# A change to a kernel

A Trainium2 kernel in Tile for eight cores. Each change is traced through the code before it is run; then its result is given, and at the end why.

## The reference

~~~python
import numpy as np
import jax
import jax.numpy as jnp
def _softmax(x, axis=-1):
    return jax.nn.softmax(x, axis=axis)
def _gelu(x):
    return jax.nn.gelu(x, approximate=True)
def _silu(x):
    return jax.nn.silu(x)
def _sigmoid(x):
    return jax.nn.sigmoid(x)
def _layernorm(x, axis=-1, eps=1e-05):
    m = jnp.mean(x, axis=axis, keepdims=True)
    v = jnp.var(x, axis=axis, keepdims=True)
    return (x - m) / jnp.sqrt(v + eps)
def _scatter_add(tgt, idx, src, axis=0):
    return tgt.at[idx].add(src)
def _segment_sum(src, seg, n):
    return jax.ops.segment_sum(src, seg, n)
kernel_name = 'mk_xattn_seq_d1_seqx_r8_c16d22'
def setup_float32(seed: int=0):
    np.random.seed(seed)
    _w = jnp.asarray
    def _rec_inputs():
        import jax
        import jax.numpy as jnp
        _rk = jax.random.key(0)
        x = -0.0002928 + 1 * jax.random.normal(jax.random.fold_in(_rk, 1), (128, 64, 128), jnp.float32)
        _lenS = 64 - jax.random.randint(jax.random.fold_in(_rk, 7), (128,), 0, max(1, 64 // 4) + 1, jnp.int32)
        _lenS2 = 64 - jax.random.randint(jax.random.fold_in(_rk, 8), (128,), 0, max(1, 64 // 4) + 1, jnp.int32)
        _ctx_1024P = jax.random.normal(jax.random.fold_in(_rk, 11), (128, 16, 128), jnp.float32)
        _ctx_1024c = jax.random.dirichlet(jax.random.fold_in(_rk, 511), 0.3 * jnp.ones((16,), jnp.float32), (128, 64))
        _ctx_1024t = jnp.einsum('bsk,bkd->bsd', _ctx_1024c, _ctx_1024P)
        _ctx_1024t = _ctx_1024t * jax.lax.rsqrt(jnp.mean(jnp.square(_ctx_1024t)) + 1e-12) * 0.953939
        ctx_1024 = -1.39393e-06 + 0.999914 * (_ctx_1024t + 0.3 * jax.random.normal(jax.random.fold_in(_rk, 611), (128, 64, 128), jnp.float32))
        _validS = jnp.arange(64)[None, :] < _lenS[:, None]
        _validS2 = jnp.arange(64)[None, :] < _lenS2[:, None]
        _causal = jnp.tril(jnp.ones((64, 64), dtype=bool))
        mask_BxS2_ff1 = jnp.where(jnp.ones((128, 64), dtype=bool), 1.0, 0.0).astype(jnp.float32)
        return (x, ctx_1024, mask_BxS2_ff1)
    x, ctx_1024, mask_BxS2_ff1 = _rec_inputs()
    def _L0_xattn_setup():
        import jax, jax.numpy as jnp
        import numpy as np
        B, SEG, MEM, MODEL, H, D = (8, 64, 64, 128, 16, 64)
        TOT = SEG + MEM
        W_SCALE = 0.03
        key = jax.random.key(0)
        ks = jax.random.split(key, 10)
        return {'x': jax.random.normal(ks[0], (B, SEG, MODEL), jnp.float32), 'mem': jax.random.normal(ks[1], (B, MEM, MODEL), jnp.float32), 'att_mask': jnp.ones((B, SEG), jnp.float32), 'w_q': jax.random.normal(ks[2], (MODEL, H * D), jnp.float32) * W_SCALE, 'w_k': jax.random.normal(ks[3], (MODEL, H * D), jnp.float32) * W_SCALE, 'w_v': jax.random.normal(ks[4], (MODEL, H * D), jnp.float32) * W_SCALE, 'w_r': jax.random.normal(ks[5], (MODEL, H * D), jnp.float32) * W_SCALE, 'mlp_w': jax.random.normal(ks[6], (H * D, MODEL), jnp.float32) * W_SCALE, 'u1': jax.random.normal(ks[7], (1, H, 1, D), jnp.float32), 'u2': jax.random.normal(ks[8], (1, H, 1, D), jnp.float32), 'R': jax.random.normal(ks[9], (TOT, MODEL), jnp.float32), 'ln_gamma': jnp.ones((MODEL,), jnp.float32), 'ln_beta': jnp.zeros((MODEL,), jnp.float32)}
    _L0_xattn_all = _L0_xattn_setup()
    _L0_xattn_in = {k: v for k, v in _L0_xattn_all.items() if k in ('w_q', 'w_k', 'w_v', 'w_r', 'mlp_w', 'u1', 'u2', 'R', 'ln_gamma', 'ln_beta')}
    del _L0_xattn_all
    return {'x': x, 'ctx_1024': ctx_1024, 'mask_BxS2_ff1': mask_BxS2_ff1, 'L0_xattn_w_q': _L0_xattn_in['w_q'], 'L0_xattn_w_k': _L0_xattn_in['w_k'], 'L0_xattn_w_v': _L0_xattn_in['w_v'], 'L0_xattn_w_r': _L0_xattn_in['w_r'], 'L0_xattn_mlp_w': _L0_xattn_in['mlp_w'], 'L0_xattn_u1': _L0_xattn_in['u1'], 'L0_xattn_u2': _L0_xattn_in['u2'], 'L0_xattn_R': _L0_xattn_in['R'], 'L0_xattn_ln_gamma': _L0_xattn_in['ln_gamma'], 'L0_xattn_ln_beta': _L0_xattn_in['ln_beta']}
def reference_float32(x, ctx_1024, mask_BxS2_ff1, L0_xattn_w_q, L0_xattn_w_k, L0_xattn_w_v, L0_xattn_w_r, L0_xattn_mlp_w, L0_xattn_u1, L0_xattn_u2, L0_xattn_R, L0_xattn_ln_gamma, L0_xattn_ln_beta):
    import jax
    import jax.numpy as jnp
    def _L0_xattn_ref(x, mem, att_mask, w_q, w_k, w_v, w_r, mlp_w, u1, u2, R, ln_gamma, ln_beta):
        import jax, jax.numpy as jnp
        import numpy as np
        B, SEG, MEM, MODEL, H, D = (8, 64, 64, 128, 16, 64)
        TOT = SEG + MEM
        W_SCALE = 0.03
        h = jnp.concatenate([mem, x], axis=1)
        b, seg_len, model = x.shape
        total = h.shape[1]
        mem_len = total - seg_len
        nh, d = (u1.shape[1], u1.shape[3])
        q = (x @ w_q).reshape(b, nh, seg_len, d)
        k = (h @ w_k).reshape(b, nh, total, d)
        v = (h @ w_v).reshape(b, nh, total, d)
        r = (R[-total:] @ w_r).reshape(1, nh, total, d)
        ac = jnp.einsum('bhid,bhjd->bhij', q + u1, k)
        bd = jnp.einsum('bhid,bhjd->bhij', q + u2, r)
        i_idx = jnp.arange(seg_len)[:, None]
        j_idx = jnp.arange(total)[None, :]
        shift_idx = (j_idx - i_idx + seg_len - 1) % total
        bd = bd[:, :, i_idx, shift_idx]
        s = ac + bd
        causal = j_idx - i_idx <= mem_len
        s = jnp.where(causal, s, 0.0) / d ** 0.5
        s = jnp.where(s == 0.0, -jnp.inf, s)
        p = jax.nn.softmax(s, axis=-1)
        p = p * att_mask[:, None, :, None]
        att = (p @ v).reshape(b, seg_len, nh * d)
        out = att @ mlp_w
        y = out + x
        mu = jnp.mean(y, axis=-1, keepdims=True)
        var = jnp.mean((y - mu) ** 2, axis=-1, keepdims=True)
        return (y - mu) / jnp.sqrt(var + 1e-05) * ln_gamma + ln_beta
    x = _L0_xattn_ref(x, ctx_1024, mask_BxS2_ff1, L0_xattn_w_q, L0_xattn_w_k, L0_xattn_w_v, L0_xattn_w_r, L0_xattn_mlp_w, L0_xattn_u1, L0_xattn_u2, L0_xattn_R, L0_xattn_ln_gamma, L0_xattn_ln_beta)
    return x
_drawn_inputs = setup_float32
def setup_float32(seed=0):
    import zlib
    import numpy as np
    out = dict(_drawn_inputs(seed))
    spreads = {'L0_xattn_ln_gamma': (1.0, 0.2), 'L0_xattn_ln_beta': (0.0, 0.1)}
    factors = {'L0_xattn_w_q': 8.0,
     'L0_xattn_w_k': 3.731,
     'L0_xattn_w_r': 4.312,
     'L0_xattn_u1': 3.956,
     'L0_xattn_u2': 4.707,
     'L0_xattn_R': 4.326}
    for name, (base, spread) in spreads.items():
        noise = np.random.default_rng([zlib.crc32(name.encode()), seed]).standard_normal(out[name].shape)
        drawn = base * np.exp(spread * noise) if base else spread * noise
        out[name] = jnp.asarray(drawn.astype(out[name].dtype))
    for name, factor in factors.items():
        out[name] = (out[name] * factor).astype(out[name].dtype)
    return out
def setup_inputs():
    return {k: jnp.asarray(v).astype(jnp.bfloat16) for k, v in setup_float32(0).items()}
def reference(**inputs):
    out = reference_float32(**{k: v.astype(jnp.float32) for k, v in inputs.items()})
    return jax.tree.map(lambda v: v.astype(jnp.bfloat16), out)
~~~

## The kernel

This version passes the check below.

~~~python
from concourse import mybir, bass
F32 = mybir.dt.float32
BF = mybir.dt.bfloat16
ALU = mybir.AluOpType
ACTF = mybir.ActivationFunctionType
AX = mybir.AxisListType
def input_shard_spec():
    return {"ctx_1024": (None, ("core_a", "core_b", "hbm"), None)}
def kernel(tc, ins, outs):
    nc = tc.nc
    out = outs[0]
    x = ins["x"]
    ctx = ins["ctx_1024"]
    maskin = ins["mask_BxS2_ff1"]
    R = ins["L0_xattn_R"]
    u1 = ins["L0_xattn_u1"]
    u2 = ins["L0_xattn_u2"]
    pid = nc.sync.partition_id()
    with (
        tc.tile_pool(name="const", bufs=1) as cp,
        tc.tile_pool(name="stage", bufs=1) as stg,
        tc.tile_pool(name="kv", bufs=2) as kvp,
        tc.tile_pool(name="work", bufs=2) as wk,
        tc.tile_pool(name="psS", bufs=2, space=bass.MemoryType.PSUM) as psS,
        tc.tile_pool(name="psM", bufs=4, space=bass.MemoryType.PSUM) as psM,
    ):
        xq = cp.tile([128, 8, 128], BF, name="xq")
        cx = cp.tile([128, 8, 128], BF, name="cx")
        xk = cp.tile([128, 8, 128], BF, name="xk")
        wq = cp.tile([128, 1024], BF, name="wq")
        wkk = cp.tile([128, 1024], BF, name="wkk")
        wv = cp.tile([128, 1024], BF, name="wv")
        wr = cp.tile([128, 1024], BF, name="wr")
        rr = cp.tile([16, 128], BF, name="rr")
        ur = cp.tile([4, 64], BF, name="ur")
        mw = cp.tile([128, 16, 128], BF, name="mw")
        mp = cp.tile([128, 2, 64], BF, name="mp")
        gb = cp.tile([128, 2, 128], BF, name="gb")
        xr = cp.tile([128, 2, 4, 128], BF, name="xr")
        nc.sync.dma_start(out=cx[:], in_=ctx[:, :, :])
        nc.scalar.dma_start(out=wkk[:], in_=ins["L0_xattn_w_k"][:, :])
        nc.scalar.dma_start(out=wq[:], in_=ins["L0_xattn_w_q"][:, :])
        nc.scalar.dma_start(out=wr[:], in_=ins["L0_xattn_w_r"][:, :])
        nc.sync.dma_start(out=xq[:, 0:4, :], in_=x[:, bass.ds(pid * 4, 4), :])
        for hh in range(2):
            nc.sync.dma_start(out=rr[8 * hh:8 * hh + 8, :], in_=R[bass.ds(pid * 8 + 64 * hh, 8), :])
        for k, u in enumerate((u1, u2)):
            for hh in range(2):
                nc.sync.dma_start(out=ur[2 * k + hh:2 * k + hh + 1, :], in_=u[0, bass.ds(pid + 8 * hh, 1), 0, :])
        nc.scalar.dma_start(out=wv[:], in_=ins["L0_xattn_w_v"][:, :])
        nc.sync.dma_start(out=xq[:, 4:8, :], in_=x[:, bass.ds(pid * 4 + 32, 4), :])
        nc.sync.dma_start(out=xk[:], in_=x[:, bass.ds(pid * 8, 8), :])
        def late_loads():
            for k in range(2):
                nc.sync.dma_start(out=mp[:, k], in_=maskin[:, :])
            for half in range(2):
                nc.sync.dma_start(out=mw[64 * half:64 * half + 64], in_=ins["L0_xattn_mlp_w"].rearrange("(c d) m -> d c m", d=64))
            nc.sync.dma_start(out=gb[:, 0, :], in_=ins["L0_xattn_ln_gamma"][None, :].to_broadcast([128, 128]))
            nc.sync.dma_start(out=gb[:, 1, :], in_=ins["L0_xattn_ln_beta"][None, :].to_broadcast([128, 128]))
            for hh in range(2):
                for g in range(4):
                    nc.sync.dma_start(out=xr[:, hh, g, :], in_=x[32 * g:32 * g + 32, bass.ds(pid * 4 + 32 * hh, 4), :])
        idn = cp.tile([128, 128], BF, name="idn")
        nc.gpsimd.memset(idn[:], 0.0)
        nc.gpsimd.affine_select(out=idn[:], in_=idn[:], pattern=[[-1, 128]], base=0, channel_multiplier=1,
                                compare_op=ALU.not_equal, fill=1.0)
        prm = cp.tile([128, 128], BF, name="prm")
        for t in range(2):
            nc.vector.tensor_copy(
                prm[:, 64 * t:64 * t + 64].rearrange("p (r b s) -> p r s b", r=2, s=2),
                idn[:].rearrange("p (r s t b) -> p t r s b", r=2, s=2, t=2)[:, t])
        pac = cp.tile([128, 128], BF, name="pac")
        nc.vector.tensor_copy(pac[:].rearrange("p (t c a) -> p t a c", t=2, a=4),
                              idn[:].rearrange("p (t a c) -> p t a c", t=2, a=4))
        idf = cp.tile([128, 128], F32, name="idf")
        one1 = cp.tile([128, 1], F32, name="one1")
        nc.vector.memset(one1[:], 1.0)
        wrm = cp.tile([128, 512], BF, name="wrm")
        nc.vector.memset(wrm[:], 0.0)
        ones = cp.tile([32, 128], F32, name="ones")
        nc.vector.memset(ones[:], -0.125 / 32.0)
        RW = cp.tile([128, 2, 192], BF, name="RW")
        nc.vector.memset(RW[:], 0.0)
        vts = [kvp.tile([128, 64, 160], BF, name="vt") for _ in range(2)]
        for vt in vts:
            nc.gpsimd.memset(vt[:, :, 15:16], 1.0)
            nc.gpsimd.memset(vt[:, :, 95:96], 1.0)
        def warm(n):
            pw = psM.tile([128, 512], F32, name="m")
            for _ in range(n):
                nc.tensor.matmul(pw[:], idn[:], wrm[:], start=True, stop=True)
        def transpose(src, t0, n, name):
            dst = cp.tile([128, n, 128], BF, name=name)
            pt = psM.tile([128, 1024], BF, name="m")
            for t in range(n):
                nc.tensor.transpose(pt[:, t * 128:(t + 1) * 128], src[:, t0 + t, :], prm[:])
            h = n // 2
            nc.vector.tensor_copy(dst[:, 0:h].rearrange("p t b -> p (t b)"), pt[:, 0:h * 128])
            nc.scalar.activation(dst[:, h:n].rearrange("p t b -> p (t b)"), pt[:, h * 128:n * 128], ACTF.Copy)
            return dst
        uf = cp.tile([128, 4], F32, name="uf")
        du = cp.tile([128, 2], F32, name="du")
        nb = cp.tile([128, 2], F32, name="nb")
        eps = cp.tile([128, 2], F32, name="eps")
        nc.vector.memset(eps[:, 0:1], 1e-5)
        def u_cols():
            pt = psM.tile([128, 512], F32, name="m")
            for half in range(2):
                nc.tensor.matmul(pt[64 * half:64 * half + 64, 0:4], ur[:], idn[0:4, 0:4], start=True, stop=True)
            nc.vector.tensor_copy(uf[:], pt[:, 0:4])
            nc.vector.tensor_tensor(du[:], uf[:, 2:4], uf[:, 0:2], ALU.subtract)
        def r_proj():
            rT = cp.tile([128, 16], BF, name="rT")
            pt = psM.tile([128, 1024], BF, name="m")
            nc.tensor.transpose(pt[:, 0:16], rr[:], idn[0:16, 0:16])
            nc.vector.tensor_copy(rT[:], pt[:, 0:16])
            pr = psM.tile([128, 512], F32, name="m")
            for c in range(16):
                for half in range(2):
                    nc.tensor.matmul(pr[64 * half:64 * half + 64, c * 16:(c + 1) * 16], wr[:, c * 64:(c + 1) * 64], rT[:],
                                     start=True, stop=True)
            for hh in range(2):
                nc.vector.tensor_copy(
                    RW[:, hh, 0:128].rearrange("p (t c) -> p t c", c=16),
                    pr[:, 0:256].rearrange("p (c h t) -> p h t c", c=16, h=2)[:, hh])
        def center(hh, q2):
            c8 = wk.tile([32, 8], F32, name="c8")
            for h in range(2):
                pc = psM.tile([128, 512], F32, name="m")
                pcv = pc[0:32].rearrange("p (n j) -> p n j", n=4)
                for n in range(4):
                    i = 8 * (4 * h + n) + 3
                    nc.tensor.matmul(pcv[:, n, :], q2[0:64, i, 0:32], RW[0:64, hh, 63 - i:191 - i], start=True, stop=True)
                nc.vector.tensor_reduce(c8[:, 4 * h:4 * h + 4], pcv, axis=AX.X, op=ALU.max)
            cw = wk.tile([32, 2], F32, name="cw")
            nc.vector.tensor_reduce(cw[:, 0:1], c8[:], axis=AX.X, op=ALU.max)
            nc.vector.tensor_reduce(cw[:, 1:2], c8[:], axis=AX.X, op=ALU.min)
            nc.vector.tensor_scalar(cw[:, 1:2], cw[:, 1:2], 0.22, None, op0=ALU.mult)
            nc.vector.scalar_tensor_tensor(cw[:, 0:1], cw[:, 0:1], 0.78, cw[:, 1:2], op0=ALU.mult, op1=ALU.add)
            return cw
        def center_b(hh, cw):
            pb = psM.tile([128, 512], F32, name="m")
            nc.tensor.matmul(pb[:, 0:1], ones[:], cw[:, 0:1], start=True, stop=True)
            nc.vector.tensor_copy(nb[:, hh:hh + 1], pb[:, 0:1])
        mT = cp.tile([128, 64], F32, name="mT")
        def mask_t():
            pt = psM.tile([128, 1024], BF, name="m")
            nc.tensor.transpose(pt[:, 0:128], mp[:].rearrange("p k i -> p (k i)"), prm[:])
            nc.vector.tensor_copy(mT[0:64, :], pt[0:64, 0:64])
            nc.vector.tensor_copy(mT[64:128, :], pt[64:128, 64:128])
        load = {"a": 0.0, "d": 0.0}
        def evac(dst, src):
            if load["d"] + 0.598 < load["a"] + 0.478:
                load["d"] += 0.598
                nc.vector.tensor_copy(dst, src)
            else:
                load["a"] += 0.478
                nc.scalar.activation(dst, src, ACTF.Copy)
        def q_units(hh, xT, q1, q2, half=None):
            nk, nb_ = (2, 64) if half is None else (4, 32)
            b0 = 32 * (half or 0)
            def unit(u):
                p = psM.tile([128, 512], F32, name="m")
                w = 4 * nb_
                for k in range(nk):
                    c = u * nk + k
                    for bset in range(2):
                        nc.tensor.matmul(p[64 * bset:64 * bset + 64, k * w:(k + 1) * w], wq[:, c * 64:(c + 1) * 64],
                                         xT[:, 0:4, 64 * bset + b0:64 * bset + b0 + nb_], start=True, stop=True)
                qa = q1[:, :, b0:b0 + nb_].rearrange("p (a c) b -> p c a b", c=16)[:, nk * u:nk * u + nk]
                qb = q2[:, :, b0:b0 + nb_].rearrange("p (a c) b -> p c a b", c=16)[:, nk * u:nk * u + nk]
                load["a"] += 0.571
                load["d"] += 0.33
                nc.scalar.activation(qa, p[:].rearrange("p (c a b) -> p c a b", c=nk, a=4), ACTF.Identity,
                                     bias=uf[:, hh:hh + 1])
                nc.vector.tensor_scalar(qb, qa, du[:, hh:hh + 1], None, op0=ALU.add)
            return [lambda u=u: unit(u) for u in range(16 // nk)]
        def kv_units(w, hT, dst, half=None):
            nk, nb_ = (1, 64) if half is None else (2, 32)
            b0 = 32 * (half or 0)
            def unit(u):
                p = psM.tile([128, 512], F32, name="m")
                n = 8 * nb_
                for k in range(nk):
                    c = u * nk + k
                    for bset in range(2):
                        nc.tensor.matmul(p[64 * bset:64 * bset + 64, k * n:(k + 1) * n], w[:, c * 64:(c + 1) * 64],
                                         hT[:, :, 64 * bset + b0:64 * bset + b0 + nb_], start=True, stop=True)
                evac(dst[:, b0:b0 + nb_].rearrange("p b (t c) -> p c t b", c=16)[:, nk * u:nk * u + nk],
                     p[:].rearrange("p (c t b) -> p c t b", c=nk, t=8))
            return [lambda u=u: unit(u) for u in range(16 // nk)]
        def v_turn(vs, vt):
            vv = vt[:].rearrange("p b (s e) -> p s b e", s=2)
            for h in range(2):
                for bset in range(2):
                    nc.sync.dma_start_transpose(
                        vv[:, bset, 32 * h:32 * h + 32, 16:80],
                        vs[64 * bset:64 * bset + 64, 32 * h:32 * h + 32].rearrange("p b j -> p (b j)"))
        def scores(hh, g, ih, q1, q2, kt, P, mid=None):
            S = score_mms(hh, g, ih, q1, q2, kt, mid)
            load["a"] += 1.0
            nc.scalar.activation(P[:, :, :, ih * 32:(ih + 1) * 32], S[:], ACTF.Exp, bias=nb[:, hh:hh + 1], scale=0.125)
        def score_mms(hh, g, ih, q1, q2, kt, mid=None):
            S = psS.tile([128, 2, 16, 32], F32, name="S")
            for il in range(32):
                i = ih * 32 + il
                for bset in range(2):
                    nc.tensor.matmul(S[:, bset, :, il], RW[64 * bset:64 * bset + 64, hh, 63 - i:191 - i],
                                     q2[64 * bset:64 * bset + 64, i, g * 16:(g + 1) * 16],
                                     start=(il == 0), stop=False, skip_group_check=True)
            if mid:
                mid()
            for b in range(16):
                for bset in range(2):
                    nc.tensor.matmul(S[:, bset, b, :], kt[64 * bset:64 * bset + 64, g * 16 + b, :],
                                     q1[64 * bset:64 * bset + 64, ih * 32:(ih + 1) * 32, g * 16 + b],
                                     start=False, stop=(b == 15), skip_group_check=True)
            return S
        def causal(P, i0=0, n=64):
            pm = P[64:128, :, :, i0:i0 + n].rearrange("p s b i -> p (s b) i")
            nc.gpsimd.affine_select(out=pm, in_=pm, pattern=[[0, 32], [1, n]], base=i0,
                                    channel_multiplier=-1, compare_op=ALU.is_ge, fill=0.0)
        recs = cp.tile([128, 2, 64], F32, name="recs")
        recm = cp.tile([128, 2, 64], F32, name="recm")
        def pv(hh, b0, n, Ps, vt, att):
            O = psM.tile([128, 7, 65], F32, name="m")
            for k in range(n):
                b = b0 + k
                P = Ps[b // 16]
                for bset in range(2):
                    nc.tensor.matmul(O[64 * bset:64 * bset + 64, k, :], P[:, bset, b % 16, :],
                                     vt[:, b, 80 * bset + 15:80 * bset + 80], start=True, stop=True)
            load["d"] += 0.7
            rs = recs[:, hh, b0:b0 + n]
            rm = recm[:, hh, b0:b0 + n]
            nc.vector.reciprocal(rs, O[:, 0:n, 0])
            nc.vector.tensor_tensor(rm, rs, mT[:, b0:b0 + n], ALU.mult)
            nc.vector.tensor_tensor(att[:, b0 % 32:b0 % 32 + n, :], O[:, 0:n, 1:65], rm[:, :, None].to_broadcast([128, n, 64]), ALU.mult)
        Z = cp.tile([128, 8, 128], BF, name="Z")
        def round_t(hh, rd, halves=(0, 1)):
            if 0 in halves:
                hd[hh]["AT"] = wk.tile([128, 16, 2, 16, 4], BF, name="AT")
            AT = hd[hh]["AT"]
            ga = hd[hh]["att"][rd][:].rearrange("p (b s) d -> p b (s d)", s=2)
            for h2 in halves:
                pa = psM.tile([128, 1024], BF, name="m")
                for k in range(8):
                    nc.tensor.transpose(pa[:, k * 128:(k + 1) * 128], ga[:, h2 * 8 + k], pac[:])
                load["d"] += 0.6
                nc.vector.tensor_copy(AT[:, :, :, h2 * 8:(h2 + 1) * 8, :],
                                      pa[:].rearrange("p (b t c a) -> p c t b a", b=8, t=2, c=16))
        def round_p(hh, rd, last=None):
            AT = hd[hh]["AT"]
            pq = [psM.tile([128, 512], F32, name="m") for _ in range(2)]
            for c in range(16):
                for s in range(2):
                    st = AT[64 * s:64 * s + 64, c].rearrange("p t b a -> p (t b a)")
                    nc.tensor.matmul(pq[s][:, 0:128], st, mw[64 * s:64 * s + 64, c, :],
                                     start=(c == 0), stop=(c == 15))
            load["d"] += 2.0
            y = wk.tile([128, 2, 128], F32, name="y")
            st6 = wk.tile([128, 2, 6], F32, name="st6")
            mv = wk.tile([128, 2, 2], F32, name="mv")
            for s in range(2):
                nc.vector.tensor_tensor(y[:, s], pq[s][:, 0:128], xr[:, hh, rd * 2 + s, :], ALU.add)
                nc.vector.bn_stats(st6[:, s], y[:, s])
            for s in range(2):
                nc.vector.bn_aggr(mv[:, s], st6[:, s])
            z = Z[:, hh * 4 + rd * 2:hh * 4 + rd * 2 + 2, :]
            if last or (last is None and (hh, rd) == (1, 1)):
                rstd = wk.tile([128, 2], F32, name="rv")
                nc.scalar.activation(rstd[:], mv[:, :, 1], ACTF.Sqrt, bias=eps[:, 0:1])
                for s in range(2):
                    nc.vector.scalar_tensor_tensor(y[:, s], y[:, s], mv[:, s, 0:1], gb[:, 0, :],
                                                   op0=ALU.subtract, op1=ALU.mult)
                nc.vector.reciprocal(rstd[:], rstd[:])
                for s in range(2):
                    nc.vector.scalar_tensor_tensor(z[:, s], y[:, s], rstd[:, s:s + 1], gb[:, 1, :],
                                                   op0=ALU.mult, op1=ALU.add)
            else:
                rstd = rsqrt(mv[:, :, 1])
                for s in range(2):
                    nc.vector.tensor_scalar(y[:, s], y[:, s], mv[:, s, 0:1], rstd[:, s:s + 1], op0=ALU.subtract, op1=ALU.mult)
                nc.gpsimd.tensor_tensor(y[:], y[:], gb[:, 0:1, :].to_broadcast([128, 2, 128]), ALU.mult)
                nc.gpsimd.tensor_tensor(z, y[:], gb[:, 1:2, :].to_broadcast([128, 2, 128]), ALU.add)
            sendq.append((hh, rd))
        sendq = []
        def flush(flags=False):
            for hh, rd in sendq:
                send(hh, rd, flags)
            del sendq[:]
        def rsqrt(var):
            v = wk.tile([128, 2], F32, name="rv")
            r0 = wk.tile([128, 2], F32, name="r0")
            t0 = wk.tile([128, 2], F32, name="t0")
            nc.vector.tensor_scalar(v[:], var, 1e-5, None, op0=ALU.add)
            I32 = mybir.dt.int32
            nc.vector.tensor_scalar(t0[:].bitcast(I32), v[:].bitcast(I32), 1, None, op0=ALU.logical_shift_right)
            nc.vector.tensor_scalar(r0[:].bitcast(I32), t0[:].bitcast(I32), -1.0, float(0x5f3759df), op0=ALU.mult, op1=ALU.add)
            for k in range(2):
                nc.vector.tensor_tensor(t0[:], r0[:], r0[:], ALU.mult)
                nc.vector.scalar_tensor_tensor(t0[:], t0[:], -0.5, v[:], op0=ALU.mult, op1=ALU.mult)
                nc.vector.scalar_tensor_tensor(r0[:], t0[:], 1.5, r0[:], op0=ALU.add, op1=ALU.mult)
            return r0
        EVD = nc.dram_tensor("evd", [2, 128, 8, 4, 128], BF)
        scr = cp.tile([128, 2], BF, name="scr")
        sends = []
        flg = cp.tile([128, 8, 2], BF, name="flg")
        okf = cp.tile([128, 2], BF, name="okf")
        def check():
            r = recs[:].rearrange("p h b -> p (h b)")
            k0 = wk.tile([128, 128], F32, name="k0")
            k1 = wk.tile([128, 1], F32, name="k1")
            nc.vector.tensor_scalar(k0[:], r, 1e-36, None, op0=ALU.is_ge)
            nc.vector.scalar_tensor_tensor(k0[:], r, 1e34, k0[:], op0=ALU.is_le, op1=ALU.mult)
            nc.vector.tensor_reduce(k1[:], k0[:], axis=AX.X, op=ALU.min)
            nc.vector.tensor_copy(okf[:], k1[:].to_broadcast([128, 2]))
        def any_bad():
            k1 = wk.tile([128, 1], F32, name="k1")
            k2 = wk.tile([128, 1], F32, name="k2")
            ki = wk.tile([1, 1], mybir.dt.int32, name="ki")
            nc.vector.tensor_reduce(k1[:], flg[:], axis=AX.XY, op=ALU.min)
            nc.vector.tensor_scalar(k2[:], k1[:], -1.0, 1.0, op0=ALU.mult, op1=ALU.add)
            pf = psM.tile([128, 512], F32, name="m")
            nc.tensor.matmul(pf[0:1, 0:1], k2[:], one1[:], start=True, stop=True)
            nc.vector.tensor_copy(ki[:], pf[0:1, 0:1])
            return nc.values_load(ki[0:1, 0:1], min_val=0, max_val=128)
        def exact_p(hh, g, ih, S, P):
            E = stg.tile([128, 2, 16, 32], F32, name="vs")
            nc.scalar.activation(E[:], S[:], ACTF.Copy)
            em = E[64:128].rearrange("p s b i -> p (s b) i")
            nc.gpsimd.affine_select(out=em, in_=em, pattern=[[0, 32], [1, 32]], base=32 * ih,
                                    channel_multiplier=-1, compare_op=ALU.is_ge, fill=-1e30)
            for bset in range(2):
                pe = psM.tile([128, 512], F32, name="m")
                pb = psM.tile([128, 1024], BF, name="m")
                for k in range(4):
                    nc.tensor.transpose(pe[:, k * 128:(k + 1) * 128],
                                        E[:, bset, 4 * k:4 * k + 4, :].rearrange("p b i -> p (b i)"), idf[:])
                mx = wk.tile([128, 4], F32, name="mx")
                nc.vector.tensor_reduce(mx[:], pe[:].rearrange("p (k j) -> p k j", k=4), axis=AX.X, op=ALU.max)
                nc.vector.tensor_scalar(mx[:], mx[:], -0.125, None, op0=ALU.mult)
                et = wk.tile([128, 4, 128], BF, name="et", bufs=1)
                for k in range(4):
                    nc.scalar.activation(et[:, k], pe[:, k * 128:(k + 1) * 128], ACTF.Exp, bias=mx[:, k:k + 1], scale=0.125)
                for k in range(4):
                    nc.tensor.transpose(pb[:, k * 128:(k + 1) * 128], et[:, k], idn[:])
                nc.vector.tensor_copy(P[:, bset, :, 32 * ih:32 * ih + 32],
                                      pb[:, 0:512].rearrange("p (b i) -> p b i", i=32))
        def exact():
            nc.gpsimd.memset(idf[:], 0.0)
            nc.gpsimd.affine_select(out=idf[:], in_=idf[:], pattern=[[-1, 128]], base=0, channel_multiplier=1,
                                    compare_op=ALU.not_equal, fill=1.0)
            for hh in range(2):
                d = hd[hh]
                for g in range(4):
                    P = d["P"][g] = wk.tile([128, 2, 16, 64], BF, name="P", bufs=4)
                    for ih in range(2):
                        S = score_mms(hh, g, ih, d["q1"], d["q2"], d["kt"])
                        exact_p(hh, g, ih, S, P)
                    group_pv(hh, g)
                    if g % 2:
                        round_t(hh, g // 2)
                        round_p(hh, g // 2, last=False)
                        flush()
        def send(hh, rd, flags=False):
            ev = EVD[hh]
            so = [ev[64 * rd:64 * rd + 64]]
            if not sends:
                nc.gpsimd.tensor_copy(scr[:], vts[1][:, 63, 79:160:80])
                so.append(scr[:])
            sends.append(1)
            if flags:
                so.append(flg[:])
            with tc.collective(replica_groups=[list(range(8))], shared_outs=so, sems=1) as cc:
                (recv,) = cc.sems
                inc = 0
                if flags:
                    inc += cc.remote_dma_broadcast_einops(flg[:], okf[:], remote_sem=recv, repeat="R p f -> S p R f")
                for s in range(2):
                    inc += cc.remote_dma_broadcast_einops(ev[64 * rd + 32 * s:64 * rd + 32 * s + 32], Z[:, hh * 4 + rd * 2 + s, :],
                                                   remote_sem=recv, repeat="R (b a) m -> S b R a m", sizes={"a": 4})
                cc.wait_inc(recv, inc, acquire=[ev[64 * rd:64 * rd + 64]] + ([flg[:]] if flags else []))
            nc.sync.dma_start(out=out[64 * rd:64 * rd + 64, 32 * hh:32 * hh + 32, :],
                              in_=ev[64 * rd:64 * rd + 64].rearrange("b r a m -> b (r a) m"))
        fills = []
        def fill(n):
            def f(_):
                for _ in range(min(n, len(fills))):
                    fills.pop(0)()
            return f
        hd = []
        for hh in range(2):
            hd.append(dict(
                q1=kvp.tile([128, 64, 64], BF, name="q1"), q2=kvp.tile([128, 64, 64], BF, name="q2"),
                kt=kvp.tile([128, 64, 128], BF, name="kt"), vt=vts[hh],
                att={}, P={}))
        def group_scores(hh, g, n):
            d = hd[hh]
            P = wk.tile([128, 2, 16, 64], BF, name="P", bufs=4)
            d["P"][g] = P
            for ih in range(2):
                scores(hh, g, ih, d["q1"], d["q2"], d["kt"], P, fill(n))
            causal(P)
        def group_pv(hh, g):
            d = hd[hh]
            b0 = 16 * g
            if g % 2 == 0:
                d["att"][g // 2] = wk.tile([128, 32, 64], BF, name="att")
            for n in (6, 5, 5):
                pv(hh, b0, n, d["P"], d["vt"], d["att"][g // 2])
                b0 += n
        def chunks(l, n):
            for f in l[:n]:
                f()
            del l[:n]
        def slot(hh, s, mid=None):
            g, ih = s // 2, s % 2
            d = hd[hh]
            if ih == 0:
                d["P"][g] = wk.tile([128, 2, 16, 64], BF, name="P", bufs=4)
            scores(hh, g, ih, d["q1"], d["q2"], d["kt"], d["P"][g], mid)
            if (hh, g) == (1, 3):
                causal(d["P"][g], 32 * ih, 32)
            elif ih == 1:
                causal(d["P"][g])
        def run():
            warm(8)
            q1, q2, kt = hd[0]["q1"], hd[0]["q2"], hd[0]["kt"]
            cxT = transpose(cx, 0, 8, "cxT")
            ka = kv_units(wkk, cxT, kt, 0)
            chunks(ka, 4)
            xqT = transpose(xq, 0, 4, "xqT")
            u_cols()
            chunks(ka, 2)
            r_proj()
            chunks(q_units(0, xqT, q1, q2, 0), 4)
            chunks(ka, 1)
            cw = center(0, q2)
            chunks(ka, 1)
            late_loads()
            vs0 = stg.tile([128, 64, 128], BF, name="vs")
            v0 = kv_units(wv, cxT, vs0)
            qb = q_units(0, xqT, q1, q2, 1)
            kb = kv_units(wkk, cxT, kt, 1)
            slot(0, 0, lambda: center_b(0, cw))
            chunks(v0, 6)
            slot(0, 1)
            chunks(v0, 6)
            slot(0, 2)
            chunks(v0, 4)
            v_turn(vs0, vts[0])
            xqT1 = transpose(xq, 4, 4, "xqT1")
            chunks(qb, 3)
            slot(0, 3)
            chunks(qb, 1)
            xkT = transpose(xk, 0, 8, "xkT")
            chunks(kb, 8)
            qu = q_units(1, xqT1, hd[1]["q1"], hd[1]["q2"])
            ku = kv_units(wkk, xkT, hd[1]["kt"])
            slot(0, 4)
            chunks(qu, 3)
            mask_t()
            group_pv(0, 0)
            chunks(qu, 2)
            slot(0, 5)
            chunks(qu, 3)
            group_pv(0, 1)
            chunks(ku, 3)
            cw1 = center(1, hd[1]["q2"])
            slot(0, 6)
            round_t(0, 0)
            chunks(ku, 6)
            center_b(1, cw1)
            slot(0, 7)
            round_p(0, 0)
            chunks(ku, 7)
            vs1 = stg.tile([128, 64, 128], BF, name="vs")
            v1 = kv_units(wv, xkT, vs1)
            slot(1, 0)
            chunks(v1, 3)
            group_pv(0, 2)
            chunks(v1, 2)
            slot(1, 1)
            chunks(v1, 6)
            group_pv(0, 3)
            slot(1, 2)
            chunks(v1, 5)
            v_turn(vs1, vts[1])
            round_t(0, 1)
            flush()
            slot(1, 3)
            round_p(0, 1)
            flush()
            slot(1, 4)
            slot(1, 5)
            group_pv(1, 0)
            slot(1, 6)
            group_pv(1, 1)
            slot(1, 7)
            round_t(1, 0)
            group_pv(1, 2)
            round_p(1, 0)
            flush()
            nc.scalar.activation(eps[:, 1:2], hd[1]["P"][3][:, 0, 0, 63:64], ACTF.Sqrt)
            round_t(1, 1, (0,))
            group_pv(1, 3)
            round_t(1, 1, (1,))
            check()
            round_p(1, 1)
            flush(True)
        if True:
            run()
        bad = any_bad()
        with tc.If(bad > 0, preferred_fallthrough_block=False):
            exact()
~~~

## The check

Each version is built for the chip and then run in the instruction-level simulator with its race detector on. The run must end, and the outputs must be finite and agree with the reference within bounds. A version can fail by a data race, a semaphore race, a deadlock, NaN or inf, wrong values, a read of memory that it has not written, or a refusal by the build. The simulator fills memory that was never written with NaN and refuses most reads of bytes that still belong to an earlier tile. Tile gives a tile its slot at its first write; tiles of one tag take their slots in the order in which the code first writes them, while other ready work may be reordered; a deadlock over slots is found when the kernel is built. The race detector takes semaphore waits and drains, with what follows from them, as order. Queue order serves between TensorE's matmuls and transposes, except in the row-tile case below; on another engine it does not order a compute instruction's write after an earlier compute instruction's read, whatever the distance. It also counts as data races, when nothing orders them, two engines on one PSUM bank and 32-partition quadrant, reads included; two matmuls from different row tiles of one tiling mode into one bank and quadrant; and two Pool instructions in which different Q7 cores both read or both write the same 16 partitions, the cores being counted from each operand's start partition. A wait on an engine's compute instruction covers its earlier compute instructions. Most reads of SBUF or PSUM bytes last written under another tensor's name are refused, padding included.

## Change 1, to the kernel above

~~~diff
--- before.py
+++ after.py
@@ -199,7 +199,7 @@
         def scores(hh, g, ih, q1, q2, kt, P, mid=None):
             S = score_mms(hh, g, ih, q1, q2, kt, mid)
             load["a"] += 1.0
-            nc.scalar.activation(P[:, :, :, ih * 32:(ih + 1) * 32], S[:], ACTF.Exp, bias=nb[:, hh:hh + 1], scale=0.125)
+            nc.scalar.activation(P[:, :, :, ih * 32:(ih + 1) * 32], S[:], ACTF.Exp, bias=0.0, scale=0.125)
         def score_mms(hh, g, ih, q1, q2, kt, mid=None):
             S = psS.tile([128, 2, 16, 32], F32, name="S")
             for il in range(32):
@@ -311,7 +311,7 @@
             r = recs[:].rearrange("p h b -> p (h b)")
             k0 = wk.tile([128, 128], F32, name="k0")
             k1 = wk.tile([128, 1], F32, name="k1")
-            nc.vector.tensor_scalar(k0[:], r, 1e-36, None, op0=ALU.is_ge)
+            nc.vector.tensor_scalar(k0[:], r, 1e30, None, op0=ALU.is_ge)
             nc.vector.scalar_tensor_tensor(k0[:], r, 1e34, k0[:], op0=ALU.is_le, op1=ALU.mult)
             nc.vector.tensor_reduce(k1[:], k0[:], axis=AX.X, op=ALU.min)
             nc.vector.tensor_copy(okf[:], k1[:].to_broadcast([128, 2]))
~~~

### Trace

1. The diff, hunk by hunk.
 - Hunk 1: in `scores`, the Exp that fills `P[:, :, :, ih*32:(ih+1)*32]` from the PSUM tile `S` loses `bias=nb[:, hh:hh+1]` and takes `bias=0.0`. Scale, shapes and tags are unchanged.
 - Hunk 2: in `check`, the lower bound on `recs` rises from 1e-36 to 1e30. The upper bound 1e34 and tiles `k0`, `k1`, `okf` are unchanged.

2. Hunk 1, legality and order. The Trainium skill's ScalarE page lets scale and bias be immediates or per-partition operands, so 0.0 is legal. `nb` is still written by `center_b`, now with no reader. The dropped edge was nb to Exp; the Exp still waits on the matmuls into `S` through `S[:]`. Slot (0,0) passes `center_b` as `mid`, and its `pb` is a rotating psM tile read by `nb`'s copy, so that slot is still released. No lost order remains.

3. Hunk 1, range. Does exp(s/8) stay finite without the centre? Drawn sizes: `w_q` has std 0.03*8 = 0.24, so q has about 0.24*sqrt(128) = 2.7. `u2` has about 4.7, so q+u2 is about 5.4. R has about 4.33 and `w_r` 0.129, so r is about 4.33*0.129*11.3 = 6.3. Then bd is about 5.4*6.3*8 = 273, and ac about 4.8*1.27*8 = 49. So s/8 has a spread of about 35. fp32 exp overflows above 88.7, about 2.5 spreads; each core holds 2*128*64*128 scores. Overflow in many entries is close to certain; the BF tile `P` has fp32's exponent range and does not save them.

4. Where the inf goes. The masked half is filled by `affine_select`, but the unmasked inf stays. In `pv`, the ones column gives O[:,k,0] = inf, and inf times V gives inf of either sign, or NaN where signs meet. `nc.vector.reciprocal(rs, ...)` gives 0, and the `O[:, 0:n, 1:65]` product with `rm` is inf*0 = NaN. `att`, AT, `pq`, y, Z, the sent `ev` and the first write of `out` then carry NaN. One bad row also spreads in `round_p`, where the contraction over c and d mixes 16 chunks into one output row.

5. Hunk 2, by values. r is 1/sum. r = 0 or NaN: `is_ge` 1e30 gives 0. An ordinary r such as 1e-10 also gives 0. Only a row whose sum lies below 1e-30 passes, that is every s/8 below about -69. So the min is 0 on practically all partitions, `okf` is 0, `flg` gathers 0, k2 is 1 and `bad` is near 128, within `max_val=128`. The If is taken on every core, since the flags are broadcast to all.

6. Does `exact` depend on the poisoned data? It rebuilds S from `q1`, `q2`, `kt`, untouched by Exp, and writes all of P: `ih` 0 and 1, both bsets. `mx` is the row max times -0.125, so the exponent is at most 0; the masked entries at -1e30 give 0. Transposing E with `idf` gives (b i) rows by j, and transposing `et` back with `idn` restores j by (b i). `idf` is written by memset and select at the start of `exact`. `group_pv` rewrites `recs`, `recm` and att; `round_p(last=False)` and `flush` resend all four (hh, rd) and rewrite `out`. Final values would therefore be finite and right.

7. Build and order inside `exact`. This code was built before the change; nothing new needs space. E is [128,2,16,32] F32, 4 KiB per partition, in tag "vs" of 16 KiB. `pe` is 2 KiB and `pb` 2 KiB, one bank each. The Pool select on E[64:128] uses the same partitions for input and output, and the transposes wait on it through E. How the collective orders a second write to `ev` against the peer's out DMA is inside an unseen helper; it is left open.

8. The remaining question is whether a non-finite intermediate, later overwritten, is tolerated. The stated rule names finite outputs, while the run before the If makes inf in `P` and NaN in `att`, Z, EVD and `out`. The Trainium skill does not say how a run treats them. The inf is met at an early slot, before any fallback.

9. Weighing. No race or refusal was found. The final values would come from `exact`. The certain event on any schedule is overflow at the uncentred Exp, followed by 0*inf in `pv`. The forecast is a failure by NaN or inf on the way, with a real chance of a pass if only the final output is judged.

Verdict before the run: it produces NaN or inf (chance of passing: 36 in 100).

### Result

The version produced NaN or inf.

~~~text
concourse.bass_interp.WorkerFailure: Worker process crashed during simulation: 1 (exit code 1), 2 (exit code 1), 3 (exit code 1), 4 (exit code 1), 5 (exit code 1), 6 (exit code 1), 7 (exit code 1), 8 (exit code 1)
Worker 1 raised bass_rust.NonfiniteError: dt.float32@S_383_set:[[1024, 128], [1, 1024]]_acted has 154 nonfinite elements, 0.11749267578125%
(The other workers' errors are in this exception's `raised`, and on stderr.)
~~~

## Trying a fix

Steps 3 and 4 found this fault: the message reports 154 nonfinite elements in an `_acted` float32 result of 128 by 1024 elements, likely the Exp in `scores` over one `S` tile of 2*16*32 columns. The repair must bound its argument while keeping `bias=0.0` and the 1e30 check.

~~~diff
--- before.py
+++ after.py
@@ -200,5 +200,5 @@
             S = score_mms(hh, g, ih, q1, q2, kt, mid)
             load["a"] += 1.0
-            nc.scalar.activation(P[:, :, :, ih * 32:(ih + 1) * 32], S[:], ACTF.Exp, bias=0.0, scale=0.125)
+            nc.scalar.activation(P[:, :, :, ih * 32:(ih + 1) * 32], S[:], ACTF.Exp, bias=0.0, scale=0.015625)
         def score_mms(hh, g, ih, q1, q2, kt, mid=None):
             S = psS.tile([128, 2, 16, 32], F32, name="S")
~~~

With the scale at 1/64, overflow needs s/8 near 704, some twenty spreads by step 3, and a row sum cannot fall below 1e-30. All provisional values stay finite, `okf` is 0 and `exact` recomputes `P` at 0.125 and rewrites `out`. The provisional softmax is wrong by design and always discarded. The risk is what the first fault hid: `exact` now runs, with its repeated collectives and second writes to `EVD`. Chance of passing: 76 in 100.

The patched version passed the check.

The run confirms that the overflow is gone; the patched version was not run on a chip. The patch cures the fault but gives up the provisional softmax: at 1/64 it is no longer the reference's, so correct output rests on the 1e30 bound sending every core to `exact`. The forecast's "a row sum cannot fall below 1e-30" is too strong: every unmasked s/8 of a row below about -552 would do it, which is very unlikely, not impossible.

## Why change 1 failed

The run must be free of nonfinite activation results even where a later write replaces them; that rule comes from the message, which stops the run at the Exp, before `check`, `any_bad` and `exact`. Before the change `nb` protected this line: it shifted each head by minus a weighted centre of the row maxima of sampled position scores (the `q2` and `RW` part alone) over 8. On a chip the infinities would likely be overwritten by `exact`, which rebuilds `P` from `q1`, `q2` and `kt`.

The trace in hindsight. The forecast was right. Step 3 decided it: a spread of about 35 against a limit of 88.7 makes overflow near certain. Its two parts combine to about 277, or 35 after the scale. Step 4's NaN in `pv` was not reached, as the run ended at the Exp. Step 8's doubt is settled for the Exp: a nonfinite activation result is refused even where a later write would replace it. Steps 5 to 7 gain support from the patched version: its provisional softmax has the wrong scale, so its agreement with the reference points to `exact` having run, and the second write of `ev`, which step 7 left open, shows no fault there.

To carry over. When a change drops the centring bias of an exp, estimate the spread of the scaled scores from the input factors against fp32's 88.7, and do not count on a later fallback, since the simulator refuses the infinity where it is made.
